# A change to a kernel

A Trainium2 kernel in raw Bass. Each change is traced through the code before it is run; then its result is given, and at the end why.

## The kernel

This version passes the check below. Parts that the changes do not touch are left out, as marked.

~~~python
from contextlib import ExitStack
import numpy as np
import concourse.bass as bass
from concourse import mybir
F32 = mybir.dt.float32
F32R = mybir.dt.float32r
I32 = mybir.dt.int32
ALU = mybir.AluOpType
ACT = mybir.ActivationFunctionType
AX = mybir.AxisListType.X
P = 128
NB, S, HID = 4, 256, 512
T = NB * S
NT = T // P
# ... lines 15 to 17 left out
NH = 32
# ... lines 19 to 25 left out
NG = NH // 2
E, DK, R = 8, 32, 16
W1F = HID + 2 * E * DK + E * R
def f32(ap):
    return ap.bitcast(F32)
def need(eng, sem, value):
    if isinstance(value, int) and value <= 0:
        return
    eng.wait_ge(sem, value)
def loop(eng, n, body):
    body(0)
    with eng.Fori(1, n) as i:
        body(i)
def plain(eng, sem):
    eng.sem_inc(sem, 1)
# ... lines 41 to 47 left out
    def sb(self, name, shape, dt=F32):
        return self.ctx.enter_context(self.nc.sbuf_tensor(f"{self.tag}_{name}", shape, dt))
# ... lines 50 to 53 left out
def build(nc, io):
    with ExitStack() as ctx:
# ... lines 56 to 59 left out
        g["ident"] = k.sb("ident", [P, P])
# ... lines 61 to 90 left out
def attention0_prepare(nc, k, io, g):
    res, ident = g["res"], g["ident"]
# ... lines 93 to 96 left out
    cs = k.sb("cs", [P, NT, P], F32R)
    acc0 = k.ps("acc0")
    acc1 = k.ps("acc1")
    with ExitStack() as ctx:
# ... lines 101 to 106 left out
        bias = t.sb("bias", [P, 3])
        zero = t.sb("zero", [P, P])
        banks = [t.ps(f"b{i}") for i in range(4)]
        s_x, s_w = k.sem("x_in"), k.sem("w_in")
        s_xk = [k.sem(f"xk{i}") for i in range(KC)]
        s_res = k.sem("res_in")
        s_id, s_whi, s_wlo = k.sem("ident"), k.sem("whi"), k.sem("wlo")
# ... lines 114 to 117 left out
        with nc.Block() as block:
            @block.sync
            def _(sp):
                sp.dma_start(wraw[:, :, :], io["w_down0"].rearrange("(c p) n -> p c n", p=P)).then_inc(s_w, 16)
                for c in range(KC):
                    sp.dma_start(xraw[:, c, :], io["xT"][c * P:(c + 1) * P, :]).then_inc(s_xk[c], 16)
                sp.dma_start(bias[:, :], io["b_down0"]).then_inc(s_x, 16)
                sp.dma_start(res[:, :, :], io["x"].rearrange("(t p) n -> p t n", p=P)).then_inc(s_res, 16)
                sp.wait_ge(s_res, 16)
            @block.gpsimd
            def _(pool):
                pool.memset(ident[:, :], 0.0).then_inc(s_id, 1)
                pool.memset(zero[:, :], 0.0).then_inc(s_id, 1)
                pool.wait_ge(s_id, 2)
                pool.affine_select(out=ident[:, :], in_=ident[:, :], compare_op=ALU.not_equal, fill=1.0, base=0,
                                   pattern=[[-1, P]], channel_multiplier=1).then_inc(s_id, 1)
            @block.scalar
            def _(act):
                act.wait_ge(s_w, 16)
# ... lines 137 to 141 left out
                for i, (m, n) in enumerate(chunks):
                    tok = slice(n * HALF, (n + 1) * HALF)
                    act.wait_ge(s_mm, i + 1)
                    if m == 2:
                        act.activation(kvraw[:, tok], banks[i % 2][:, :], ACT.Identity,
                                       bias=bias[:, m:m + 1]).then_inc(s_raw, 1)
                        act.wait_ge(s_raw, n + 1)
                        act.activation(kv[0][:, tok], kvraw[:, tok], ACT.Identity).then_inc(s_hi, 1)
                    else:
                        out = qa[0] if m == 0 else qb
                        act.activation(out[:, tok], banks[i % 2][:, :], ACT.Identity,
                                       bias=bias[:, m:m + 1]).then_inc(s_hi, 1)
                for n in range(2):
                    act.wait_ge(s_tr, n + 1)
                    src = banks[2 + n][:, :].rearrange("p (t l) -> p t l", l=P)
                    act.activation(cs[:, 4 * n:4 * n + 4, 0:KVL], src[:, :, 0:KVL], ACT.Identity).then_inc(s_chi, 1)
            @block.vector
            def _(dve):
                dve.wait_ge(s_whi, 1)
                dve.tensor_tensor(wlo[:, :, :], wraw[:, :, :], f32(whi[:, :, :]), ALU.subtract).then_inc(s_wlo, 1)
                for c in range(KC):
                    dve.wait_ge(s_xhi, c + 1)
                    dve.tensor_tensor(xlo[:, c, :], xraw[:, c, :], f32(xhi[:, c, :]), ALU.subtract).then_inc(s_xlo, 1)
                dve.wait_ge(s_x, 16)
                for i, (m, n) in enumerate(chunks):
                    tok = slice(n * HALF, (n + 1) * HALF)
                    dve.wait_ge(s_hi, i + 1)
                    if m == 2:
                        dve.tensor_tensor(kv[1][:, tok], kvraw[:, tok], f32(kv[0][:, tok]),
                                          ALU.subtract).then_inc(s_lo, 1)
                    else:
                        r = slice(0, P) if m == 0 else slice(QL - P, P)
                        hi, lo = (qa[0], qa[1]) if m == 0 else (qb, qb)
                        dve.scalar_tensor_tensor(out=lo[r, tok], in0=banks[i % 2][r, :], scalar=bias[r, m:m + 1],
                                                 in1=f32(hi[r, tok]), op0=ALU.add, op1=ALU.subtract).then_inc(s_lo, 1)
                for n in range(2):
                    dve.wait_ge(s_chi, n + 1)
                    src = banks[2 + n][:, :].rearrange("p (t l) -> p t l", l=P)
                    dve.tensor_tensor(cs[:, 4 * n:4 * n + 4, KVL:P], src[:, :, 0:KVL],
                                      f32(cs[:, 4 * n:4 * n + 4, 0:KVL]), ALU.subtract).then_inc(s_clo, 1)
            @block.tensor
            def _(pe):
# ... lines 184 to 195 left out
                for n in range(2):
                    for j in range(4):
                        a = (4 * n + j) * P
                        mm = pe.transpose(banks[2 + n][:, j * P:(j + 1) * P], kvraw[:, a:a + P], ident[:, :])
                    mm.then_inc(s_tr, 1)
                for acc in (acc0, acc1):
                    for j in range(4):
                        pe.matmul(acc[:, j * P:(j + 1) * P], zero[:, :], zero[:, :], start=(j == 0), stop=False,
                                  skip_group_check=True)
    return dict(qa=qa, qb=qb, kv=kv, cs=cs, acc=(acc0, acc1))
# ... lines 206 to 211 stand in the diff
        wk = w[:, 2 * P:2 * P + KVL]
        rope = w[:, 2 * P + KVL:2 * P + KVL + 2 * ROPE].rearrange("p (a n) -> p a n", a=2)
        bcols = w[:, W0 - 2:W0]
        wv = t.sb("wv", [P, VH])
        wvs = (t.sb("wv_hi", [P, VH], F32R), t.sb("wv_lo", [P, VH], F32R))
        gm = t.sb("gm", [P, 2, P])
# ... lines 218 to 229 stand in the diff
        bo = t.ps("bo")
        s_w, s_wv, s_tick = k.sem("w0_in"), k.sem("wv_in"), g["tick"]
        s_gmm, s_graw, s_gpool, s_ghi, s_glo = (k.sem(x) for x in ("g_mm", "g_raw", "g_pool", "g_hi", "g_lo"))
        s_qmm, s_qhi, s_qlo = k.sem("q_mm"), k.sem("q_hi"), k.sem("q_lo")
        s_smm, s_max, s_exp, s_inv, s_norm = (k.sem(x) for x in ("s_mm", "s_max", "s_exp", "s_inv", "s_norm"))
# ... lines 235 to 273 stand in the diff
                    act.wait_ge(s_graw, h + 1)
                    act.wait_ge(s_gpool, h + 1)
                    act.activation(gms[0][:, :, :], gm[:, :, :], ACT.Identity).then_inc(s_ghi, 1)
                def query(p, par):
                    act.wait_ge(s_qmm, p + 1)
                    act.activation(q[par][0][:, :], bq[:, :], ACT.Identity, bias=gb[:, :]).then_inc(s_qhi, 1)
# ... lines 280 to 316 stand in the diff
                    dve.wait_ge(s_gmm, h + 1)
                    dve.tensor_scalar(gm[:, :, 0:KVL], bq[:, 0:2 * KVL].rearrange("p (a n) -> p a n", a=2), SCALE0,
                                      None, ALU.mult)
                    dve.wait_ge(s_gpool, h + 1)
                    dve.tensor_scalar(gb[0:KVL, :], bq[0:KVL, 2 * KVL:2 * KVL + 1], SCALE0, None,
                                      ALU.mult).then_inc(s_graw, 1)
                def merged_lo(h):
                    dve.wait_ge(s_ghi, h + 1)
                    dve.tensor_tensor(gms[1][:, :, :], gm[:, :, :], f32(gms[0][:, :, :]), ALU.subtract)\
                       .then_inc(s_glo, 1)
                def query(p, par):
                    dve.wait_ge(s_qhi, p + 1)
                    dve.scalar_tensor_tensor(out=q[par][1][:, :], in0=bq[:, :], scalar=gb[:, 0:1],
                                             in1=f32(q[par][0][:, :]), op0=ALU.add, op1=ALU.subtract)\
# ... lines 331 to 379 stand in the diff
                    pe.wait_ge(s_w, 16 * h + 16)
                    need(pe, s_qlo, 2 * h)
                    for a in range(2):
                        pe.matmul(bq[:, a * KVL:(a + 1) * KVL], w[:, a * P:(a + 1) * P], wk, start=(a == 0),
                                  stop=True, skip_group_check=True)
                    pe.matmul(bq[0:KVL, 2 * KVL:2 * KVL + 1], wk, bcols[:, 0:1], start=False, stop=True,
                              skip_group_check=True).then_inc(s_gmm, 1)
                def query(h, p, c):
                    pe.wait_ge(s_glo, h + 1)
                    need(pe, s_qlo, p)
                    tok = slice(c * HALF, (c + 1) * HALF)
                    matmul3(pe, bq[:, :], (gms[0][:, 0, :], gms[1][:, 0, :]), (qa[0][:, tok], qa[1][:, tok]), True,
                            False)
                    pe.matmul(bq[:, :], gms[0][:, 1, :], qb[:, tok], start=False, stop=False, skip_group_check=True)
                    pe.matmul(bq[:, :], gms[1][:, 1, :], qb[:, tok], start=False, stop=True, skip_group_check=True)\
                      .then_inc(s_qmm, 1)
                def scores(s, p, b):
                    pe.wait_ge(s_qlo, p + 1)
                    need(pe, s_exp, s - 1)
                    par = b // 2
                    keys = slice(b * S, (b + 1) * S)
                    for i in range(2):
                        a = (b % 2) * S + i * P
                        m = matmul3(pe, bs[b % 2][:, i * S:(i + 1) * S],
                                    (q[par][0][:, a:a + P], q[par][1][:, a:a + P]),
                                    (kv[0][:, keys], kv[1][:, keys]), i == 0, i == 1)
                    m.then_inc(s_smm, 1)
                def turn(s, b):
                    pe.wait_ge(s_norm, s + 1)
                    need(pe, s_tlo, s - 1)
# ... lines 410 to 416 stand in the diff
                    if b % 2 == 0:
                        need(pe, s_olo, p)
# ... lines 419 to 425 stand in the diff
                def project(h, p, c):
                    pe.wait_ge(s_olo, p + 1)
# ... lines 428 to 459 stand in the diff
        t = Kit(nc, ctx, "o")
        wo = t.sb("wo", [P, HID])
        bv = t.sb("bv", [P, NH])
        bvs = t.sb("bvs", [P, 1])
        bo = t.sb("bo", [P, HID])
        os = t.sb("os", [P, T])
        banks = [t.ps(f"b{i}") for i in range(2)]
        s_in, s_b, s_os, s_pre, s_mm, s_add = (k.sem(x) for x in ("oo_in", "oo_b", "oo_os", "oo_pre", "oo_mm", "oo_add"))
        with nc.Block() as block:
            @block.sync
            def _(sp):
                sp.dma_start(bv[:, :], io["bv0"]).then_inc(s_in, 16)
                sp.dma_start(wo[:, :], io["wo0"]).then_inc(s_in, 16)
                sp.dma_start(bo[:, :], io["bo0"][None, :].to_broadcast([P, HID])).then_inc(s_in, 16)
# ... lines 474 to 479 left out
            def _(dve):
                dve.wait_ge(s_in, 48)
                dve.tensor_reduce(bvs[:, :], bv[:, :], AX, ALU.add).then_inc(s_b, 1)
# ... lines 483 to 487 left out
            def _(act):
                act.wait_ge(s_b, 1)
                for c in range(2):
                    act.activation(os[:, c * HALF:(c + 1) * HALF], acc[c][:, :], ACT.Identity, bias=bvs[:, :])\
# ... lines 492 to 500 left out
def layernorm(nc, k, g, nth):
    res, ident = g["res"], g["ident"]
# ... lines 503 to 510 left out
    s_c, s_st, s_mv, s_add, s_rs, s_xn, s_cp, s_t, s_hi, s_lo = g["ln"].values()
    base = nth * NT
    with nc.Block() as block:
        @block.gpsimd
        def _(pool):
            pool.memset(mh[:, :], -0.5).then_inc(s_c, 1)
            pool.wait_ge(s_c, nth + 1)
            def round_(i):
                for u in range(2):
                    j = 2 * i + u
                    need(pool, s_add, base + j + 1)
                    pool.tensor_tensor(rs[:, :], mv[:, 1:2], mh[:, :], ALU.pow).then_inc(s_rs, 1)
                    need(pool, s_xn, base + j + 1)
                    plain(pool, s_tick)
                    pool.tensor_copy(res[:, bass.ds(j, 1), :].rearrange("p a n -> p (a n)"), xn[:, u, :])\
                        .then_inc(s_cp, 1)
            loop(pool, NT // 2, round_)
        @block.vector
        def _(dve):
            def round_(i):
                for u in range(2):
# ... lines 532 to 542 left out
                    dve.tensor_scalar(xn[:, u, :], row, mv[:, 0:1], rs[:, 0:1], ALU.subtract, ALU.mult)\
                       .then_inc(s_xn, 1)
                    need(dve, s_hi, base + j + 1)
                    dve.tensor_tensor(xlo[:, :, bass.ds(j * P, P)], banks[u][:, :].rearrange("p (c n) -> p c n", c=KC),
                                      f32(xhi[:, :, bass.ds(j * P, P)]), ALU.subtract).then_inc(s_lo, 1)
            loop(dve, NT // 2, round_)
        @block.scalar
        def _(act):
            def round_(i):
                for u in range(2):
                    j = 2 * i + u
                    need(act, s_t, base + j + 1)
                    act.activation(xhi[:, :, bass.ds(j * P, P)], banks[u][:, :].rearrange("p (c n) -> p c n", c=KC),
                                   ACT.Identity).then_inc(s_hi, 1)
            loop(act, NT // 2, round_)
        @block.tensor
        def _(pe):
            def round_(i):
                for u in range(2):
                    j = 2 * i + u
                    need(pe, s_xn, base + j + 1)
                    need(pe, s_lo, base + 2 * i)
                    for c in range(KC):
                        m = pe.transpose(banks[u][:, c * P:(c + 1) * P], xn[:, u, c * P:(c + 1) * P], ident[:, :])
                    m.then_inc(s_t, 1)
            loop(pe, NT // 2, round_)
def ffn0(nc, k, io, g):
# ... lines 570 to 584 left out
    s_whi = [k.sem(f"w{i}_hi") for i in range(3)]
    s_wlo = [k.sem(f"w{i}_lo") for i in range(3)]
# ... lines 587 to 589 left out
    with nc.Block() as block:
        @block.sync
        def _(sp):
            sp.dma_start(gs[:, :], io["gate_scale"]).then_inc(s_sc, 16)
            sp.dma_start(us[:, :], io["up_scale"]).then_inc(s_sc, 16)
            sp.dma_start(ds[:, :], io["down_scale"][None, :].to_broadcast([P, HID])).then_inc(s_sc, 16)
            for c in range(2):
                def round_(i):
                    n = c * NI + i
                    for j in range(3):
                        need(sp, s_wlo[j], n)
                        sp.dma_start(wi[:, j, :], io["w_ffn0"][bass.ds(i, 1), :, j * HID:(j + 1) * HID]
                                     .rearrange("a p n -> (a p) n")).then_inc(s_in[j], 16)
                loop(sp, NI, round_)
        @block.scalar
        def _(act):
# ... lines 606 to 611 left out
            for c in range(2):
                def round_(i):
                    n = c * NI + i
                    whi(0, n)
                    whi(1, n)
                    need(act, s_mm[0], n + 1)
                    need(act, s_h, n)
                    act.activation(act_g[:, :], bg[:, :], ACT.Silu, scale=gs[:, bass.ds(i, 1)]).then_inc(s_sg, 1)
                    need(act, s_h, n + 1)
                    need(act, s_mm[2], n)
                    act.activation(hs[0][:, :], h[:, :], ACT.Identity).then_inc(s_hhi, 1)
                    whi(2, n)
                loop(act, NI, round_)
        @block.vector
        def _(dve):
            dve.wait_ge(s_sc, 48)
            def wlo(j, n):
                dve.wait_ge(s_whi[j], n + 1)
                dve.tensor_tensor(ws[1][:, j, :], wi[:, j, :], f32(ws[0][:, j, :]), ALU.subtract).then_inc(s_wlo[j], 1)
            for c in range(2):
                def round_(i):
                    n = c * NI + i
                    wlo(0, n)
                    wlo(1, n)
                    need(dve, s_sg, n + 1)
                    need(dve, s_mm[1], n + 1)
                    need(dve, s_hlo, n)
                    dve.scalar_tensor_tensor(out=h[:, :], in0=bu[:, :], scalar=us[:, bass.ds(i, 1)], in1=act_g[:, :],
                                             op0=ALU.mult, op1=ALU.mult).then_inc(s_h, 1)
                    need(dve, s_hhi, n + 1)
                    dve.tensor_tensor(hs[1][:, :], h[:, :], f32(hs[0][:, :]), ALU.subtract).then_inc(s_hlo, 1)
                    wlo(2, n)
                loop(dve, NI, round_)
                dve.wait_ge(s_mm[2], (c + 1) * NI)
                for j in range(4):
                    if c or j >= 2:
                        dve.wait_ge(s_res, 4 * c + j - 1)
                    dve.tensor_tensor(y[:, j % 2, :], bd[j][:, :], ds[:, :], ALU.mult).then_inc(s_y, 1)
# ... lines 650 to 657 left out
        def _(pe):
# ... lines 659 to 664 left out
            def down(n, first):
                pe.wait_ge(s_hlo, n + 1)
                pe.wait_ge(s_wlo[2], n + 1)
                for j in range(4):
                    hh = tuple(x[:, j * P:(j + 1) * P] for x in hs)
                    m = matmul3(pe, bd[j][:, :], hh, (ws[0][:, 2, :], ws[1][:, 2, :]), first, False)
                m.then_inc(s_mm[2], 1)
            for c in range(2):
                tok = slice(c * HALF, (c + 1) * HALF)
                def step(i, first=False, second=False):
# ... lines 675 to 679 left out
                    if not first:
                        down(n - 1, second)
                step(0, first=True)
# ... lines 683 to 685 left out
                with pe.Fori(2, NI) as i:
                    step(i)
                down(c * NI + NI - 1, False)
def attention1(nc, k, io, g):
    res, ident = g["res"], g["ident"]
# ... lines 691 to 697 left out
    ws = {n: (k.sb(f"w{n}_hi", [P, m], F32R), k.sb(f"w{n}_lo", [P, m], F32R)) for n, m in PIECES}
    qk = [(k.sb(f"qk{i}_hi", [P, 4, HALF], F32R), k.sb(f"qk{i}_lo", [P, 4, HALF], F32R)) for i in range(2)]
    v = [(k.sb(f"v{i}_hi", [P, 4, 2 * DV], F32R), k.sb(f"v{i}_lo", [P, 4, 2 * DV], F32R)) for i in range(2)]
    oT = [(k.sb(f"oT{i}_hi", [P, 2, HALF], F32R), k.sb(f"oT{i}_lo", [P, 2, HALF], F32R)) for i in range(2)]
    pr = k.sb("pr", [P, 3 * P])
    pt = (k.sb("pt_hi", [P, 3 * P], F32R), k.sb("pt_lo", [P, 3 * P], F32R))
    mask = k.sb("mask", [P, P])
    nmax, rsum, rinv = k.sb("nmax", [P, 2]), k.sb("rsum", [P, 2]), k.sb("rinv", [P, 2])
    bj = [k.ps(f"bj{i}") for i in range(3)]
    bs = [k.ps(f"bs{i}") for i in range(2)]
    bt = k.ps("bt")
# ... lines 709 to 716 left out
    s_smm, s_mk, s_max, s_exp, s_inv, s_norm = (k.sem(x) for x in ("smm", "mk", "max", "exp", "inv", "norm"))
    s_tmm, s_thi, s_tlo, s_pv, s_ohi, s_olo = (k.sem(x) for x in ("tmm", "thi", "tlo", "pv", "ohi", "olo"))
    QK = ("q0", "k0", "q1", "k1")
    def sweep(eng, prologue, body, epilogue):
        for t in range(4):
            prologue(t)
        body(0, True, False)
        with eng.Fori(1, NG - 1) as gr:
            body(gr, False, False)
        body(NG - 1, False, True)
        epilogue()
    with nc.Block() as block:
        @block.sync
        def _(sp):
            def round_(gr):
                for n in ("q0", "k0", "v", "q1", "k1", "o"):
                    m = dict(PIECES)[n]
                    need(sp, s_wlo[n], gr)
                    sp.dma_start(raw[n][:, :], io["w_attn1"][bass.ds(gr, 1), :, off[n]:off[n] + m]
                                 .rearrange("a p n -> (a p) n")).then_inc(s_in[n], 16)
            loop(sp, NG, round_)
        @block.gpsimd
        def _(pool):
# ... lines 740 to 743 left out
            def split(n, gr, used):
# ... lines 745 to 750 left out
                pool.tensor_tensor(ws[n][1][:, :], raw[n][:, :], f32(ws[n][0][:, :]), ALU.subtract)\
                    .then_inc(s_wlo[n], 1)
            def body(gr, last):
                r = 4 + 8 * gr
                if not last:
                    split("q0", gr + 1, [(s_jmm[0], r + 1)])
                    split("k0", gr + 1, [(s_jmm[0], r + 2)])
                    split("v", gr + 1, [(s_jmm[2], r + 2)])
                    split("q1", gr + 1, [(s_jmm[0], r + 3)])
                    split("k1", gr + 1, [(s_jmm[0], r + 4)])
                split("o", gr, [(s_jmm[2], r + 4)])
            for n in ("q0", "k0", "v", "q1", "k1"):
                split(n, 0, [])
            def round_(gr):
                body(gr, False)
            loop(pool, NG - 1, round_)
            body(NG - 1, True)
# ... lines 768 to 775 left out
        def _(pe):
            def project(kind, bank, r, gr, t, c):
# ... lines 778 to 803 left out
            def step(s, r, gr, c, t, has_next, has_prev, attend=True):
# ... lines 805 to 811 left out
                if attend:
# ... lines 813 to 816 left out
                    q = [tuple(x[:, 2 * hd, b * S + i * P:b * S + (i + 1) * P] for x in qk[par]) for i in range(2)]
                    kk = [tuple(x[:, 2 * hd + 1, b * S:b * S + (i + 1) * P] for x in qk[par]) for i in range(2)]
                    matmul3(pe, bs[t % 2][:, 0:P], q[0], kk[0], True, False)
                    matmul3(pe, bs[t % 2][:, P:3 * P], q[1], kk[1], False, True).then_inc(s_smm, 1)
                for bank in range(3):
                    if bank == 1 and attend:
                        pe.wait_ge(s_norm, s + 1)
                        need(pe, s_tlo, s)
                        for i in range(3):
                            m = pe.transpose(bt[:, i * P:(i + 1) * P], pr[:, i * P:(i + 1) * P], ident[:, :])
                        m.then_inc(s_tmm, 1)
                    if bank in kinds:
                        project(kinds[bank], bank, r, *(prv if kinds[bank] == "o" else nxt)[:1], t,
# ... lines 830 to 832 left out
                if attend:
                    pe.wait_ge(s_tlo, s + 1)
                    need(pe, s_olo, s - 1)
                    out = bo[t % 2]
                    for kt in range(2):
                        vv = tuple(x[:, 2 * b + kt, hd * DV:(hd + 1) * DV] for x in v[par])
                        p = tuple(x[:, 2 * kt * P:(2 + kt) * P] for x in pt)
                        m = matmul3(pe, out[:, kt * P:2 * P], vv, p, kt == 0, kt == 1)
                    m.then_inc(s_pv, 1)
            def body(gr, first, last):
                for c in range(2):
                    for t in range(4):
                        s = 8 * gr + 4 * c + t
                        step(s, s + 4, gr, c, t, not (last and c == 1), not (first and c == 0))
            def epilogue():
                for t in (2, 3):
                    r = 8 * NG + 4 + t - 2
                    for bank in (1, 2):
                        if t == 2:
                            pe.wait_ge(s_olo, 8 * NG)
                        project("o", bank, r, NG - 1, t, 1)
            sweep(pe, lambda t: step(None, t, 0, 0, t, True, False, attend=False), body, epilogue)
        @block.scalar
        def _(act):
# ... lines 857 to 864 left out
            def step(s, r, c, t, has_next, has_prev, attend=True):
                hd = t % 2
                if attend:
                    if not (isinstance(s, int) and s == 0):
                        outs(s - 1, (t - 1) % 4, c if t else 1 - c)
                    act.wait_ge(s_max, s + 1)
                    for i in range(2):
                        m = act.activation(pr[:, i * P:(2 * i + 1) * P], bs[t % 2][:, i * P:(2 * i + 1) * P], ACT.Exp,
                                           bias=nmax[:, i:i + 1], accum_out=rsum[:, i:i + 1])
# ... lines 874 to 879 left out
                if attend:
                    act.wait_ge(s_tmm, s + 1)
                    act.activation(pt[0][:, :], bt[:, 0:3 * P], ACT.Identity).then_inc(s_thi, 1)
# ... lines 883 to 885 left out
            def outs(s, t, c):
                act.wait_ge(s_pv, s + 1)
                b, hd = t // 2, t % 2
                act.activation(oT[c][0][:, hd, b * S:(b + 1) * S], bo[t % 2][:, 0:S], ACT.Identity)\
                   .then_inc(s_ohi, 1)
            def body(gr, first, last):
                for c in range(2):
                    for t in range(4):
                        s = 8 * gr + 4 * c + t
                        step(s, s + 4, c, t, not (last and c == 1), not (first and c == 0))
            sweep(act, lambda t: step(None, t, 0, t, True, False, attend=False), body,
                  lambda: outs(8 * NG - 1, 3, 1))
        @block.vector
        def _(dve):
            hi_count = {0: 0, 1: 0, 2: 0}
            def store(kind, bank, r, gr, t, c):
                if kind == "qk":
                    dve.wait_ge(s_jhi[0], r + 1)
                    if t % 2 == 0:
                        m = dve.scalar_tensor_tensor(out=qk[c][1][:, t, :], in0=bj[0][:, :], scalar=SCALE1,
                                                     in1=f32(qk[c][0][:, t, :]), op0=ALU.mult, op1=ALU.subtract)
                    else:
                        m = dve.tensor_tensor(qk[c][1][:, t, :], bj[0][:, :], f32(qk[c][0][:, t, :]), ALU.subtract)
                elif kind == "v":
                    dve.wait_ge(s_jhi[bank], (r - t) // 2 + t + 1)
                    j = 2 * t + bank - 1
                    m = dve.tensor_tensor(v[c][1][:, j, :], bj[bank][:, 0:2 * DV], f32(v[c][0][:, j, :]),
                                          ALU.subtract)
# ... lines 914 to 918 left out
            def outs(s, t, c):
                dve.wait_ge(s_ohi, s + 1)
                b, hd = t // 2, t % 2
                dve.tensor_tensor(oT[c][1][:, hd, b * S:(b + 1) * S], bo[t % 2][:, 0:S],
                                  f32(oT[c][0][:, hd, b * S:(b + 1) * S]), ALU.subtract).then_inc(s_olo, 1)
            def step(s, r, c, t, has_next, has_prev, attend=True):
                kinds = dict((bank, kind) for kind, bank in proj_kinds(t, has_next, has_prev))
                if attend:
                    if not (isinstance(s, int) and s == 0):
                        outs(s - 1, (t - 1) % 4, c if t else 1 - c)
                    dve.wait_ge(s_smm, s + 1)
                    sc = bs[t % 2][:, :].rearrange("p (a n) -> p a n", n=S)
                    both = mask[:, :][:, None, :].to_broadcast([P, 2, P])
                    dve.tensor_tensor(sc[:, :, 0:P], sc[:, :, 0:P], both, ALU.add).then_inc(s_mk, 1)
                    dve.wait_ge(s_mk, s + 1)
                    dve.tensor_reduce(nmax[:, 0:1], bs[t % 2][:, 0:P], AX, ALU.max, negate=True)
# ... lines 935 to 937 left out
                    dve.reciprocal(rinv[:, :], rsum[:, :]).then_inc(s_inv, 1)
                    dve.wait_ge(s_inv, s + 1)
                    dve.tensor_scalar(pr[:, 0:P], pr[:, 0:P], rinv[:, 0:1], None, ALU.mult)
                    dve.tensor_scalar(pr[:, P:3 * P], pr[:, P:3 * P], rinv[:, 1:2], None, ALU.mult)\
                       .then_inc(s_norm, 1)
                for bank in range(3):
                    if bank == 1 and attend:
                        dve.wait_ge(s_thi, s + 1)
                        dve.tensor_tensor(pt[1][:, :], bt[:, 0:3 * P], f32(pt[0][:, :]), ALU.subtract)\
                           .then_inc(s_tlo, 1)
# ... lines 948 to 953 left out
            def body(gr, first, last):
                for c in range(2):
                    for t in range(4):
                        s = 8 * gr + 4 * c + t
                        step(s, s + 4, c, t, not (last and c == 1), not (first and c == 0))
# ... lines 959 to 965 left out
def ffn1(nc, k, io, g):
    res, ident = g["res"], g["ident"]
# ... lines 968 to 997 left out
    with nc.Block() as block:
        @block.sync
        def _(sp):
            sp.dma_start(wraw[:, :, :], io["w_ffn1"].rearrange("(c p) n -> p c n", p=P)).then_inc(s_in, 16)
            sp.dma_start(braw[:, :], io["bm1"]).then_inc(s_in, 16)
            sp.dma_start(bb[:, :], io["b1"][None, :].to_broadcast([P, HID])).then_inc(s_in, 16)
            def round_(i):
                need(sp, s_yo, i + 1)
                sp.dma_start(out[bass.ds(i, 1), :, :].rearrange("a p n -> (a p) n"), yo[:, :]).then_inc(s_out, 16)
            loop(sp, NT, round_)
            sp.wait_ge(s_out, 16 * NT)
        @block.gpsimd
        def _(pool):
# ... lines 1011 to 1013 left out
            def round_(i):
                need(pool, s_v, 2 * i + 1)
                pool.tensor_tensor(rs[:, :], mv[:, 1:2], mh[:, :], ALU.pow).then_inc(s_rs, 1)
                need(pool, s_x, i + 1)
                pool.tensor_tensor(xb[:, :], x[:, :], bb[:, :], ALU.add).then_inc(s_xb, 1)
                need(pool, s_v, 2 * i + 2)
                pool.tensor_tensor(rs2[:, :], mv2[:, 1:2], mh[:, :], ALU.pow).then_inc(s_rs2, 1)
            loop(pool, NT, round_)
        @block.scalar
        def _(act):
# ... lines 1024 to 1028 left out
            def round_(i):
                need(act, s_tx, i + 1)
                act.activation(xT[0][:, :], bx[:, :], ACT.Identity).then_inc(s_xhi, 1)
                need(act, s_qk, i + 1)
                act.activation(qs[:, :], bqk[:, 0:E * DK], ACT.Identity).then_inc(s_q, 1)
                need(act, s_d, ND * i + 7)
                act.activation(ex[:, :], sc[:, :], ACT.Exp, bias=nms[:, :], scale=inv, accum_out=sm[:, :])\
                   .then_inc(s_ex, 1)
                need(act, s_tw, i + 1)
                act.activation(whT[0][:, :], bw[:, 0:P], ACT.Identity).then_inc(s_whT, 1)
            loop(act, NT, round_)
        @block.vector
        def _(dve):
            for c in range(KC):
                dve.wait_ge(s_whi, c + 1)
                dve.tensor_tensor(ws[1][:, c, :], wraw[:, c, :], f32(ws[0][:, c, :]), ALU.subtract).then_inc(s_wlo, 1)
            dve.wait_ge(s_whi, KC + 1)
            dve.tensor_tensor(bm[1][:, :], braw[:, :], f32(bm[0][:, :]), ALU.subtract).then_inc(s_wlo, 1)
            def round_(i):
# ... lines 1048 to 1059 left out
                dve.tensor_scalar(x[:, :], row, mv[:, 0:1], rs[:, 0:1], ALU.subtract, ALU.mult).then_inc(s_x, 1)
                need(dve, s_xhi, i + 1)
                dve.tensor_tensor(xT[1][:, :], bx[:, :], f32(xT[0][:, :]), ALU.subtract).then_inc(s_xlo, 1)
# ... lines 1063 to 1072 left out
                dve.tensor_tensor(wh[:, :, :], bh[:, 0:P].rearrange("p (e r) -> p e r", e=E),
                                  gate[:, :][:, :, None].to_broadcast([P, E, R]), ALU.mult).then_inc(s_wh, 1)
                need(dve, s_whT, i + 1)
                dve.tensor_tensor(whT[1][:, :], bw[:, 0:P], f32(whT[0][:, :]), ALU.subtract).then_inc(s_whl, 1)
# ... lines 1077 to 1088 left out
        def _(pe):
# ... lines 1090 to 1095 left out
            def round_(i):
# ... lines 1097 to 1105 left out
                pe.transpose(bw[:, 0:P], wh[:, :, :].rearrange("p e r -> p (e r)"), ident[:, :]).then_inc(s_tw, 1)
# ... lines 1107 to 1111 left out
def _lay_out(i):
# ... lines 1113 to 1126 left out
    bias = np.zeros((NH, P, 2), f)
# ... lines 1128 to 1175 left out
~~~

## The check

Each version is built for the chip and then run in the instruction-level simulator with its race detector on. The run must end, and the outputs must be finite and agree with the reference within bounds. A version can fail by a data race, a semaphore race, a deadlock, NaN or inf, wrong values, a read of memory that it has not written, or a refusal by the build. The simulator fills memory that was never written with NaN and refuses most reads of bytes that still belong to an earlier tile.

## Change 1, to the kernel above

~~~diff
--- before.py
+++ after.py
@@ -206,6 +206,7 @@
 def attention0_heads(nc, k, io, g, lat):
     qa, qb, kv, cs, acc = lat["qa"], lat["qb"], lat["kv"], lat["cs"], lat["acc"]
     ident = g["ident"]
+    NS, NPAIR = NB * NH, 2 * NH
     with ExitStack() as ctx:
         t = Kit(nc, ctx, "h")
         w = t.sb("w", [P, W0])
@@ -218,12 +219,12 @@
         gms = (t.sb("gm_hi", [P, 2, P], F32R), t.sb("gm_lo", [P, 2, P], F32R))
         gb = t.sb("gb", [P, 1])
         q = [(t.sb(f"q{i}_hi", [P, HALF], F32R), t.sb(f"q{i}_lo", [P, HALF], F32R)) for i in range(2)]
-        pr = [t.sb(f"pr{i}", [P, 2, S]) for i in range(2)]
-        pt = [(t.sb(f"pt{i}_hi", [P, 2, S], F32R), t.sb(f"pt{i}_lo", [P, 2, S], F32R)) for i in range(2)]
         o = [(t.sb(f"o{i}_hi", [P, HALF], F32R), t.sb(f"o{i}_lo", [P, HALF], F32R)) for i in range(2)]
-        nmax = [t.sb(f"nmax{i}", [P, 2]) for i in range(2)]
-        rsum = [t.sb(f"rsum{i}", [P, 2]) for i in range(2)]
-        rinv = [t.sb(f"rinv{i}", [P, 2]) for i in range(2)]
+        pr = [t.sb(f"pr{i}", [P, 2, S]) for i in range(NB)]
+        pt = [(t.sb(f"pt{i}_hi", [P, 2, S], F32R), t.sb(f"pt{i}_lo", [P, 2, S], F32R)) for i in range(NB)]
+        nmax = [t.sb(f"nmax{i}", [P, 2]) for i in range(NB)]
+        rsum = [t.sb(f"rsum{i}", [P, 2]) for i in range(NB)]
+        rinv = [t.sb(f"rinv{i}", [P, 2]) for i in range(NB)]
         bq = t.ps("bq")
         bs = [t.ps(f"bs{i}") for i in range(2)]
         bt = [t.ps(f"bt{i}") for i in range(2)]
@@ -235,39 +236,71 @@
         s_tmm, s_thi, s_tlo = k.sem("t_mm"), k.sem("t_hi"), k.sem("t_lo")
         s_pv, s_ohi, s_olo = k.sem("pv"), k.sem("o_hi"), k.sem("o_lo")
         s_wvh, s_wvl, s_om = k.sem("wv_hi"), k.sem("wv_lo"), k.sem("om")
-        def sweep(eng, body):
-            body(0, True, False)
-            with eng.Fori(1, NH - 1) as h:
-                body(h, False, False)
-            body(NH - 1, False, True)
+        def has(x, n):
+            return not isinstance(x, int) or 0 <= x < n
+        def sweep(round_):
+            def head(h):
+                for b in range(NB):
+                    round_(h, b)
+            head(0)
+            head(1)
+            return head
+        def run(eng, round_):
+            head = sweep(round_)
+            with eng.Fori(2, NH - 1) as h:
+                head(h)
+            head(NH - 1)
+            head(NH)
+            round_(NH + 1, 0)
         with nc.Block() as block:
             @block.sync
             def _(sp):
-                def round_(h):
+                def fetch(h):
                     need(sp, s_graw, h)
                     need(sp, s_gpool, h)
                     sp.dma_start(w[:, :], io["w_head0"][bass.ds(h, 1), :, :].rearrange("a p n -> (a p) n"))\
                       .then_inc(s_w, 16)
+                def fetch_wv(h):
                     need(sp, s_wvl, h)
                     sp.dma_start(wv[:, :], io["wv_head0"][bass.ds(h, 1), :, :].rearrange("a p n -> (a p) n"))\
                       .then_inc(s_wv, 16)
-                loop(sp, NH, round_)
+                def both(h):
+                    fetch(h + 1)
+                    fetch_wv(h)
+                fetch(0)
+                loop(sp, NH - 1, both)
+                fetch_wv(NH - 1)
             @block.gpsimd
             def _(pool):
-                def round_(h):
-                    need(pool, s_w, 16 * h + 16)
+                def rope_part(h):
+                    pool.wait_ge(s_w, 16 * h + 16)
                     need(pool, s_glo, h)
                     need(pool, s_qlo, 2 * h)
                     plain(pool, s_tick)
                     pool.tensor_scalar(gm[:, :, KVL:P], rope, SCALE0, None, ALU.mult)
                     pool.tensor_scalar(gb[:, :], bcols[:, 1:2], SCALE0, None, ALU.mult).then_inc(s_gpool, 1)
-                    need(pool, s_wv, 16 * h + 16)
+                def split_wv(h):
+                    pool.wait_ge(s_wv, 16 * h + 16)
                     need(pool, s_om, 2 * h)
                     plain(pool, s_tick)
                     pool.tensor_copy(wvs[0][:, :], wv[:, :]).then_inc(s_wvh, 1)
-                    need(pool, s_wvh, h + 1)
+                    pool.wait_ge(s_wvh, h + 1)
                     pool.tensor_tensor(wvs[1][:, :], wv[:, :], f32(wvs[0][:, :]), ALU.subtract).then_inc(s_wvl, 1)
-                loop(pool, NH, round_)
+                def norm(s, b):
+                    pool.wait_ge(s_inv, s + 1)
+                    pool.tensor_tensor(pr[b][:, :, :], pr[b][:, :, :],
+                                       rinv[b][:, :][:, :, None].to_broadcast([P, 2, S]), ALU.mult)\
+                        .then_inc(s_norm, 1)
+                def round_(h, b):
+                    s = 4 * h + b
+                    if has(s - 1, NS):
+                        norm(s - 1, (b - 1) % 4)
+                    if b == 0 and has(h + 1, NH):
+                        rope_part(h + 1)
+                    if b == 1 and has(h - 1, NH):
+                        split_wv(h - 1)
+                rope_part(0)
+                run(pool, round_)
             @block.scalar
             def _(act):
                 def merged(h):
@@ -280,37 +313,34 @@
                 def exps(s, b):
                     act.wait_ge(s_max, s + 1)
                     for i in range(2):
-                        m = act.activation(pr[b % 2][:, i, :], bs[b % 2][:, i * S:(i + 1) * S], ACT.Exp,
-                                           bias=nmax[b % 2][:, i:i + 1], accum_out=rsum[b % 2][:, i:i + 1])
+                        m = act.activation(pr[b][:, i, :], bs[b % 2][:, i * S:(i + 1) * S], ACT.Exp,
+                                           bias=nmax[b][:, i:i + 1], accum_out=rsum[b][:, i:i + 1])
                     m.then_inc(s_exp, 1)
                 def probs(s, b):
                     act.wait_ge(s_tmm, s + 1)
-                    act.activation(pt[b % 2][0][:, :, :], bt[b % 2][:, :].rearrange("p (a n) -> p a n", a=2),
+                    act.activation(pt[b][0][:, :, :], bt[b % 2][:, :].rearrange("p (a n) -> p a n", a=2),
                                    ACT.Identity).then_inc(s_thi, 1)
                 def outs(p, par):
                     act.wait_ge(s_pv, 2 * p + 2)
                     act.activation(o[par][0][:, :], bo[:, :], ACT.Identity).then_inc(s_ohi, 1)
-                def body(h, first, last):
-                    for b in range(NB):
-                        s = 4 * h + b
-                        if b == 1:
-                            query(2 * h + 1, 1)
-                        if b == 3 and not last:
-                            query(2 * h + 2, 0)
+                def round_(h, b):
+                    s = 4 * h + b
+                    if b == 0 and has(2 * h + 1, NPAIR) and not (isinstance(h, int) and h == 0):
+                        query(2 * h + 1, 1)
+                    if b == 2 and has(2 * h + 2, NPAIR):
+                        query(2 * h + 2, 0)
+                    if b % 2 and has(2 * h - 2 + b // 2, NPAIR):
+                        outs(2 * h - 2 + b // 2, b // 2)
+                    if has(s - 2, NS):
+                        probs(s - 2, (b - 2) % 4)
+                    if has(s, NS):
                         exps(s, b)
-                        if not (first and b == 0):
-                            probs(s - 1, (b - 1) % 4)
-                        if b == 1 and not first:
-                            outs(2 * h - 1, 1)
-                        if b == 3:
-                            outs(2 * h, 0)
-                        if b == 2 and not last:
-                            merged(h + 1)
+                    if b == 1 and has(h + 1, NH):
+                        merged(h + 1)
                 merged(0)
                 query(0, 0)
-                sweep(act, body)
-                probs(4 * NH - 1, 3)
-                outs(2 * NH - 1, 1)
+                query(1, 1)
+                run(act, round_)
             @block.vector
             def _(dve):
                 def merged_raw(h):
@@ -331,49 +361,42 @@
                        .then_inc(s_qlo, 1)
                 def maxes(s, b):
                     dve.wait_ge(s_smm, s + 1)
-                    dve.tensor_reduce(nmax[b % 2][:, :], bs[b % 2][:, :].rearrange("p (a n) -> p a n", a=2), AX,
+                    dve.tensor_reduce(nmax[b][:, :], bs[b % 2][:, :].rearrange("p (a n) -> p a n", a=2), AX,
                                       ALU.max, negate=True).then_inc(s_max, 1)
-                def norm(s, b):
+                def inverse(s, b):
                     dve.wait_ge(s_exp, s + 1)
-                    dve.reciprocal(rinv[b % 2][:, :], rsum[b % 2][:, :]).then_inc(s_inv, 1)
-                    dve.wait_ge(s_inv, s + 1)
-                    for i in range(2):
-                        m = dve.tensor_scalar(pr[b % 2][:, i, :], pr[b % 2][:, i, :], rinv[b % 2][:, i:i + 1], None,
-                                              ALU.mult)
-                    m.then_inc(s_norm, 1)
+                    dve.reciprocal(rinv[b][:, :], rsum[b][:, :]).then_inc(s_inv, 1)
                 def probs(s, b):
                     dve.wait_ge(s_thi, s + 1)
-                    dve.tensor_tensor(pt[b % 2][1][:, :, :], bt[b % 2][:, :].rearrange("p (a n) -> p a n", a=2),
-                                      f32(pt[b % 2][0][:, :, :]), ALU.subtract).then_inc(s_tlo, 1)
+                    dve.tensor_tensor(pt[b][1][:, :, :], bt[b % 2][:, :].rearrange("p (a n) -> p a n", a=2),
+                                      f32(pt[b][0][:, :, :]), ALU.subtract).then_inc(s_tlo, 1)
                 def outs(p, par):
                     dve.wait_ge(s_ohi, p + 1)
                     dve.tensor_tensor(o[par][1][:, :], bo[:, :], f32(o[par][0][:, :]), ALU.subtract)\
                        .then_inc(s_olo, 1)
-                def body(h, first, last):
-                    for b in range(NB):
-                        s = 4 * h + b
-                        if b == 1:
-                            query(2 * h + 1, 1)
-                        if b == 2 and not last:
-                            merged_raw(h + 1)
-                        if b == 3 and not last:
-                            query(2 * h + 2, 0)
+                def round_(h, b):
+                    s = 4 * h + b
+                    if has(s - 1, NS):
+                        inverse(s - 1, (b - 1) % 4)
+                    if has(s, NS):
                         maxes(s, b)
-                        norm(s, b)
-                        if not (first and b == 0):
-                            probs(s - 1, (b - 1) % 4)
-                        if b == 1 and not first:
-                            outs(2 * h - 1, 1)
-                        if b == 3:
-                            outs(2 * h, 0)
-                        if b == 2 and not last:
-                            merged_lo(h + 1)
+                    if b == 1 and has(h + 1, NH):
+                        merged_raw(h + 1)
+                    if b == 0 and has(2 * h + 1, NPAIR) and not (isinstance(h, int) and h == 0):
+                        query(2 * h + 1, 1)
+                    if b == 2 and has(2 * h + 2, NPAIR):
+                        query(2 * h + 2, 0)
+                    if b % 2 and has(2 * h - 2 + b // 2, NPAIR):
+                        outs(2 * h - 2 + b // 2, b // 2)
+                    if has(s - 2, NS):
+                        probs(s - 2, (b - 2) % 4)
+                    if b == 1 and has(h + 1, NH):
+                        merged_lo(h + 1)
                 merged_raw(0)
                 merged_lo(0)
                 query(0, 0)
-                sweep(dve, body)
-                probs(4 * NH - 1, 3)
-                outs(2 * NH - 1, 1)
+                query(1, 1)
+                run(dve, round_)
             @block.tensor
             def _(pe):
                 def merge(h):
@@ -410,7 +433,7 @@
                     for kt in range(2):
                         for i in range(2):
                             m = pe.transpose(bt[b % 2][:, kt * S + i * P:kt * S + (i + 1) * P],
-                                             pr[b % 2][:, i, kt * P:(kt + 1) * P], ident[:, :])
+                                             pr[b][:, i, kt * P:(kt + 1) * P], ident[:, :])
                     m.then_inc(s_tmm, 1)
                 def values(s, p, b):
                     pe.wait_ge(s_tlo, s + 1)
@@ -419,7 +442,7 @@
                     out = bo[:, (b % 2) * S:(b % 2 + 1) * S]
                     for kt in range(2):
                         for j in range(2):
-                            m = pe.matmul(out, cs[:, 2 * b + kt, :], pt[b % 2][j][:, kt, :],
+                            m = pe.matmul(out, cs[:, 2 * b + kt, :], pt[b][j][:, kt, :],
                                           start=(b % 2 == 0 and kt == 0 and j == 0), stop=(kt == 1 and j == 1),
                                           skip_group_check=True)
                     m.then_inc(s_pv, 1)
@@ -428,32 +451,29 @@
                     pe.wait_ge(s_wvl, h + 1)
                     matmul3(pe, acc[c][:, :], (wvs[0][:, :], wvs[1][:, :]), (o[c][0][:, :], o[c][1][:, :]), False,
                             False).then_inc(s_om, 1)
-                def body(h, first, last):
-                    for b in range(NB):
-                        s = 4 * h + b
-                        if b == 1:
-                            query(h, 2 * h + 1, 1)
-                        if b == 3 and not last:
-                            query(h + 1, 2 * h + 2, 0)
-                        scores(s, 2 * h + b // 2, b)
-                        if not (first and b == 0):
-                            turn(s - 1, (b - 1) % 4)
-                        if not (first and b < 2):
-                            values(s - 2, 2 * h + b // 2 - 1, (b - 2) % 4)
-                        if b == 0 and not first:
-                            project(h - 1, 2 * h - 2, 0)
-                        if b == 1 and not last:
-                            merge(h + 1)
-                        if b == 2 and not first:
-                            project(h - 1, 2 * h - 1, 1)
+                def round_(h, b):
+                    s = 4 * h + b
+                    if has(s + 1, NS):
+                        scores(s + 1, 2 * h + (b + 1) // 2, (b + 1) % 4)
+                    if b == 3 and has(h + 1, NH):
+                        query(h + 1, 2 * h + 3, 1)
+                    if b == 0 and has(h - 2, NH):
+                        project(h - 2, 2 * h - 3, 1)
+                    if b == 2 and has(h - 1, NH):
+                        project(h - 1, 2 * h - 2, 0)
+                    if has(s - 1, NS):
+                        turn(s - 1, (b - 1) % 4)
+                    if has(s - 3, NS):
+                        values(s - 3, 2 * h + (b - 3) // 2, (b - 3) % 4)
+                    if b == 0 and has(h + 1, NH):
+                        merge(h + 1)
+                    if b == 1 and has(h + 1, NH):
+                        query(h + 1, 2 * h + 2, 0)
                 merge(0)
                 query(0, 0, 0)
-                sweep(pe, body)
-                turn(4 * NH - 1, 3)
-                values(4 * NH - 2, 2 * NH - 1, 2)
-                project(NH - 1, 2 * NH - 2, 0)
-                values(4 * NH - 1, 2 * NH - 1, 3)
-                project(NH - 1, 2 * NH - 1, 1)
+                query(0, 1, 1)
+                scores(0, 0, 0)
+                run(pe, round_)
 def attention0_out(nc, k, io, g, lat):
     res, acc = g["res"], lat["acc"]
     with ExitStack() as ctx:
~~~

### Trace

1. The diff, in order.
 - NS = 128 and NPAIR = 64 are added.
 - `pr`, `pt`, `nmax`, `rsum`, `rinv` go from 2 to NB = 4 copies. `o` moves earlier in the list. PSUM is unchanged.
 - `sweep` is replaced by `has`/`sweep`/`run`: heads 0 and 1 unrolled, `Fori(2, NH - 1)`, then heads 31, 32 and `round_(33, 0)`.
 - sync: `fetch(h + 1)` runs one head ahead of `fetch_wv(h)`.
 - gpsimd: `rope_part` and `split_wv` are split apart. `norm` moves here from vector and increments `s_norm`.
 - scalar, vector, tensor: stages are re-timed and indexed by `b` instead of `b % 2`.

2. Space. `pr` grows 2 × 2 KiB and `pt` 4 × 2 KiB, so 12 KiB plus a few bytes. The total cannot be formed from the printed lines (W0 is unseen). Some tensors live here are modest: res 16 KiB, qa/qb/kv about 20 KiB, cs 4 KiB. PSUM is acc0, acc1, bq, two bs, two bt, bo: eight banks, as before.

3. Trip bounds. `has` admits any non-int, so inside Fori (h = 2..30) every guard must be truly valid. The extremes are h+1 = 31, pair 2h+3 = 63 and h-2 = 0, all in range.
 - h = 31: scores(128), query(64) and merge(32) are suppressed.
 - h = 32 (s = 128..131): turn(127) at b=0; values 125, 126, 127 at b=0, 1, 2; outs(62) at b=1 and outs(63) at b=3; project(30, 61, 1), then project(31, 62, 0); split_wv(31) at b=1.
 - `round_(33, 0)`: only project(31, 63, 1).
 - Start: the `h == 0` test skips query(1), which the prologue has done.

 Every item occurs once.

4. Pair arithmetic in tensor. `values(s - 3, 2 * h + (b - 3) // 2, ...)`: b=0 gives pair 2h-2 for s'=4h-3; b=1 and b=2 give 2h-1 for 4h-2 and 4h-1; b=3 gives 2h for 4h. `scores(s + 1, 2 * h + (b + 1) // 2, ...)` at b=3 gives pair 2h+2 and batch 0. Both are right.

5. Could the engines wait in a ring? A middle head h:
 - PE (h,0): scores(4h+1); project(h-2, 2h-3) needs `s_olo` 2h-2, from DVE (h-1,3); turn(4h-1) needs norm(4h-1), Pool (h,0), after DVE's leading inverse; values(4h-3); merge(h+1) needs `s_qlo` 2h+2, from DVE query(2h+1) in (h,0). That query follows ACT query(2h+1), fed by PE query in (h-1,3).
 - Pool (h,0): rope_part(h+1) needs `s_w` 16h+32, `s_glo` h+1 and `s_qlo` 2h+2. None depends on later Pool work.
 - DVE (h,1): inverse(4h), maxes(4h+1), merged_raw(h+1) (merge and rope_part from (h,0)), outs(2h-2) (ACT outs, fed by values(4h-3) in PE (h,0)), probs(4h-1), merged_lo(h+1).
 - PE (h,1): values(4h-2) needs `s_olo` 2h-1, which is that outs. The closing query(2h+2) needs `s_glo` h+2, which is that merged_lo; ACT merged(h+1) follows exps(4h+1), whose maxes DVE has already issued.
 - PE (h,2): project(h-1, 2h-2) needs `s_wvl` h, from Pool split_wv(h-1) in (h,1). That needs `s_om` 2h-2, met by PE (h,0).
 - PE (h,3): scores(4h+4) needs `s_qlo` 2h+3 from DVE (h,2); values(4h) needs `s_olo` 2h from DVE outs(2h-1) in (h,3), fed by values(4h-1) in PE (h,2).

 Each wait is met by work already reachable, so no ring forms.

6. Sync. fetch(h+1) waits `s_graw` and `s_gpool` at h+1, so head h's readers of `w` (merge through `s_gmm`, then rope_part) are done. fetch_wv(h) waits `s_wvl` h, after both reads of `wv`. Order for h=0: fetch(0), fetch(1), fetch_wv(0). fetch_wv(h) waits only split_wv(h-1), so rope_part(h+2) is not starved. Each of `s_w` and `s_wv` has one DMA in flight.

7. Does exps(s) overwrite `pr[b]` while turn(s-4) or norm(s-4) still uses it? exps itself waits only `s_max`, but ACT's `probs(s - 2, ...)` just before waits `s_tmm` s-1. That covers turn(s-2) and earlier, and turn(s-4) had waited `s_norm`. The same chain covers `rsum[b]` (inverse(s-4) preceded norm(s-4)). `rinv[b]`: inverse(s) waits `s_exp` s+1, which inherits it. `nmax[b]`: inverse(s-1) precedes maxes(s), and its `s_exp` s covers exps(s-4). Closed.

8. `pt[b]`: ACT probs(s) waits turn(s), issued in PE round s+1; values(s-4) is issued in round s-1. The Trainium skill's TensorE page says matmuls start and complete in program order, so the reads are over. DVE's low half follows `s_thi`.

9. Banks. `bq`: merge and each query wait for the preceding pair's `s_qlo`, and query(2h+2) waits merged_lo, after merged_raw's reads. `bs`: scores(s) needs `s_exp` s-1, so exps(s-2), hence maxes(s-2), is over. `bt`: turn(s) needs `s_tlo` s-1. `bo`: an even value waits `s_olo` p, and outs waits both `s_pv`. No two engines meet in one bank unordered.

10. `q[1]`: ACT query(2h+1) waits PE query(2h+1), issued in (h-1,3) after scores(4h-1), the last user of pair 2h-1. `q[0]`: query(2h+2) follows scores(4h+1). `o[0]`: outs(2h-2) waits values(4h-3) in (h,0), after project of pair 2h-4 in (h-1,2). `o[1]`: outs(2h-1) waits values(4h-1) in (h,2), after project of 2h-3 in (h,0). `wvs`: split_wv(h-1) waits `s_om` 2h-2. `gms`: ACT merged(h+1) comes after merge(h+1), which PE issues after query(2h+1). `gb`: rope_part waits `s_qlo` 2h+2.

11. The new Pool operand. `pool.tensor_tensor(pr[b]..., rinv[b]...to_broadcast([P, 2, S]), ALU.mult)` is fp32 with all operands in SBUF. The Trainium skill's GPSIMD page bars PSUM and lists elementwise work as slower, not illegal. `pr[b]` comes from exps(s) through `s_exp`, inverse, `s_inv`; `rinv[b]` comes from the same inverse. Partitions match core by core, so no cross-core hazard between Pool instructions arises. `s_norm` now has Pool as its sole incrementer. The product equals the former per-column scaling.

12. Weighing. No unordered access, ring or misindexed trip was found. The riskiest new access is ACT's exps into `pr[b]`, now also used by Pool; `act.wait_ge(s_tmm, s + 1)` in probs(s-2) closes it. The remaining doubt is the unprinted space total and the builder's handling of the longer code. The forecast is that the version will pass.

Verdict before the run: it passes the check (chance of passing: 88 in 100).

### Result

The version passed the check.

## Why change 1 passed

A near version deadlocked:

~~~text
DeadlockException: Deadlock detected!
simulate(): machine quiescent with 17 timeline(s) still parked — deadlock:
  core 0 I-294: parked on SemWait { wait: SyncWait { sync_type: semaphore, id: 130, ant_name: Some("a_w0_in"), wait_mode: sem_ge_imm, wait_value: Some(48), wait_reg: None }, receive_overhead_ns: 8 }
  core 0 I-427: parked on SemWait { wait: SyncWait { sync_type: semaphore, id: 133, ant_name: Some("a_g_raw"), wait_mode: sem_ge_imm, wait_value: Some(3), wait_reg: None }, receive_overhead_ns: 4 }
[cut]
~~~

From that version to this one:

~~~diff
--- before.py
+++ after.py
@@ -261,8 +261,14 @@
                     sp.dma_start(w[:, :], io["w_head0"][bass.ds(h, 1), :, :].rearrange("a p n -> (a p) n"))\
                       .then_inc(s_w, 16)
+                def fetch_wv(h):
                     need(sp, s_wvl, h)
                     sp.dma_start(wv[:, :], io["wv_head0"][bass.ds(h, 1), :, :].rearrange("a p n -> (a p) n"))\
                       .then_inc(s_wv, 16)
-                loop(sp, NH, fetch)
+                def both(h):
+                    fetch(h + 1)
+                    fetch_wv(h)
+                fetch(0)
+                loop(sp, NH - 1, both)
+                fetch_wv(NH - 1)
             @block.gpsimd
             def _(pool):
~~~

The easiest place to break was the sync queue, which feeds both `w` and `wv` and issues in program order. Pool's `round_` runs `rope_part(h + 1)` at b=0 and `split_wv(h - 1)` at b=1, so `rope_part(2)` in round (1,0) stands before `split_wv(0)` in round (1,1). `rope_part(2)` waits `s_w` at 48, the third load of `w`. That load must therefore not stand behind `s_wvl` at 1, which only `split_wv(0)` raises.

In the passing version `both(h)` calls `fetch(h + 1)` before `fetch_wv(h)`. The order is w0, w1, wv0, w2, wv1, so `w` for head 2 is issued before the wait for `s_wvl` 1.

The near version used `loop(sp, NH, fetch)` with both loads in one body, giving w0, wv0, w1, then `need(sp, s_wvl, 1)`. Sync waits for `split_wv(0)`, Pool waits in `rope_part(2)`, and the third `w` load stays behind sync's wait.

The message shows `a_w0_in` awaited at 48 by I-294 (likely `rope_part(2)` or `merge(2)`) and `a_g_raw` at 3 by I-427 (likely scalar's `merged(2)`, downstream of the ring). The cut list does not show sync's own wait. The rule comes from the code: a queue parked on a semaphore issues nothing behind it.

On a chip. No chip run of this version is shown, and a pass in the simulator leaves that open.

The trace in hindsight. The forecast was right. Step 6 decided it: "fetch_wv(h) waits only split_wv(h-1), so rope_part(h+2) is not starved". Recounted, `split_wv(h - 1)` stands in Pool round (h,1) and `rope_part(h + 2)` in (h+1,0), so the wait is met first. Step 5 supplies the rest of the ring check. 

Step 2's qa/qb/kv sizes rested on left-out shapes, and W0 was unseen; the pass settles that the space fits and that the builder accepts the code. Step 12 called the exps write into `pr[b]` the riskiest access, while the near version broke on the order of the sync loads, which step 6 had already closed.

To carry over. When a consumer queue is re-timed so that one load's use moves a head earlier than another's, list the loads and waits of the issuing queue in order, and check that no load sits behind a wait whose increment comes after that load's own consumer.
